# A change to a kernel

A Trainium2 kernel in raw Bass. Each change is traced through the code before it is run; then its result is given, and at the end why.

## The inputs

From the reference program:

~~~python
kernel_name = 'mk_seq_preln_d2_jaxref_r4_4d40c8'
~~~

The reference program's inputs, by name, type and shape:

~~~text
L0_attn_x: float32 [8, 512, 256]
L0_attn_wq: float32 [256, 256]
L0_attn_bq: float32 [256]
L0_attn_wk: float32 [256, 256]
L0_attn_bk: float32 [256]
L0_attn_wv: float32 [256, 256]
L0_attn_bv: float32 [256]
L0_attn_wo: float32 [256, 256]
L0_attn_bo: float32 [256]
L0_attn_cos: float32 [800, 16]
L0_attn_sin: float32 [800, 16]
L0_ffn_router_weight: float32 [256, 8]
L0_ffn_w1: float32 [8, 256, 704]
L0_ffn_w2: float32 [8, 352, 256]
L1_attn_ln_g: float32 [256]
L1_attn_ln_b: float32 [256]
L1_attn_W_in: float32 [1024, 256]
L1_attn_conv_w: float32 [512, 1, 4]
L1_attn_conv_b: float32 [512]
L1_attn_W_x: float32 [48, 512]
L1_attn_W_dt: float32 [512, 16]
L1_attn_b_dt: float32 [512]
L1_attn_A_log: float32 [512, 16]
L1_attn_Dp: float32 [512]
L1_attn_W_out: float32 [256, 512]
L1_ffn_gate_W: float32 [256, 8]
L1_ffn_gate_b: float32 [8]
L1_ffn_expert_W: float32 [8, 256, 256]
L1_ffn_expert_b: float32 [8, 256]
~~~

## The kernel

This version passes the check below. Parts that the changes do not touch are left out, as marked.

~~~python
from contextlib import ExitStack
import numpy as np
import concourse.bass as bass
from concourse import mybir
ALU = mybir.AluOpType
ACT = mybir.ActivationFunctionType
AX = mybir.AxisListType
F32 = mybir.dt.float32
F32R = mybir.dt.float32r
P = 128
D = 256
NB, T = 8, 512
NT = NB * T // P
NH = 16
DK = D // NH
NJ = D // DK
SCALE = DK ** -0.5
HEADS = (0, 2, 1, 3)
def wait(eng, sem, value):
    if not isinstance(value, int) or value > 0:
        eng.wait_ge(sem, value)
def attention_phase(nc, all_sems, A, x_out):
    with ExitStack() as ctx:
        sb = lambda name, shape, dt=F32: ctx.enter_context(nc.sbuf_tensor("at_" + name, shape, dt))
        sem = lambda name: all_sems("at_" + name)
        x_in = A["x"]
        ident = sb("ident", [P, P])
        cosb, sinb, signb = (sb(n, [P, D]) for n in ("cosb", "sinb", "signb"))
        cols = sb("cols", [P, 11])
        bqk = sb("bqk", [P, 4])
        wraw = sb("wraw", [P, 2, 2, D])
        wrot = sb("wrot", [P, 2, D])
        w_hi = sb("w_hi", [P, 2, 2, D], F32R)
        w_lo = sb("w_lo", [P, 2, 2, D], F32R)
# ... lines 35 to 38 left out
        eps = sb("eps", [P, 1])
        xin = sb("xin", [P, 4, D])
        stats = sb("stats", [P, 6])
# ... lines 42 to 53 stand in the diff
        mx = sb("mx", [P, 2, 16])
        nm = sb("nm", [4, 512])
        nm_parts = sb("nm_parts", [4, 2, 512], F32R)
        probs = sb("probs", [P, 4, 4, 512])
        oc = sb("oc", [P, 512])
        sums = sb("sums", [P, 512])
# ... lines 60 to 66 stand in the diff
        o_ps = ctx.enter_context(nc.psum_tensor("at_o_ps", [P, 512], F32))
        f_ps = ctx.enter_context(nc.psum_tensor("at_f_ps", [P, 512], F32))
        w_in, wprep, const_set = sem("w_in"), sem("wprep"), sem("const_set")
        x_loaded = [sem(f"x_loaded{r}") for r in range(4)]
        stats_done, aggr_done = sem("stats_done"), sem("aggr_done")
        ln_done, rsq_done = sem("ln_done"), sem("rsq_done")
        pool_chain = sem("pool_chain")
# ... lines 74 to 80 stand in the diff
        mT_ready, nm_made, nm_hi_ready, nm_ready, nm_stored, nm_rows = (sem(n) for n in ("mT_ready", "nm_made", "nm_hi_ready", "nm_ready", "nm_stored", "nm_rows"))
# ... lines 82 to 90 stand in the diff
                first = [(ident, A["ident"]), (cosb, A["cosb"]), (sinb, A["sinb"]), (signb, A["signb"]),
                         (cols, A["at_cols"]), (wv, A["wvT"].rearrange("(k c) e -> c k e", k=2)),
                         (bvt, A["bvt"]), (wo, A["wo_pad"]), (bo, A["bo_rep"])]
                for dst, src in first:
                    sp.dma_start(dst[tuple(slice(None) for _ in dst.shape)], src).then_inc(w_in, 16)
                for m in range(2):
                    if m:
                        sp.wait_ge(wprep, 5)
                    for v, n in enumerate((("wqT", "wqTs"), ("wkT", "wkTs"))[m]):
                        sp.dma_start(wraw[:, v, :, :], A[n].rearrange("(k c) e -> c k e", k=2)).then_inc(w_in, 16)
                def load_stack(u):
                    r, n = u % 4, u // 4
# ... lines 103 to 114 stand in the diff
                    wait(sp, nm_rows, 32 * (u - 3))
                    sp.dma_start(nscr[r].rearrange("s h (c n) -> c (s h) n", c=4),
                                 nm_parts[:, :, :].bitcast(F32).rearrange("c s (h n) -> c (s h) n", h=4)).then_inc(nm_stored, 16)
                    sp.wait_ge(nm_stored, 16 * (u + 1))
                    for half in range(2):
# ... lines 120 to 146 stand in the diff
                        n = t // 4
                        wait(sp, x_stored, 16 * (n - 1))
                        sp.dma_start(xo[:, n % 2, :, :], x_in[n * 4 * P:(n + 1) * 4 * P, :].rearrange("(k p) c -> p k c", p=P)).then_inc(xo_loaded, 16)
                sp.wait_ge(x_stored, 16 * NB)
            @block.gpsimd
            def _(pool):
                fills = [(eps[:, :], 1e-5), (vau[:, :, :, :, :], 1.0), (qst[:, :, :, :].bitcast(F32), 0.0)]
                fills += [(kst[a:a + 32, :, :, :].bitcast(F32), v) for a, v in ((0, 0.0), (32, 1.0), (64, 0.0), (96, 1.0))]
                for n, (dst, value) in enumerate(fills):
                    wait(pool, const_set, n)
                    pool.memset(dst, value).then_inc(const_set, 1)
                def chain(ins, count):
# ... lines 159 to 189 stand in the diff
                        chain(pool.tensor_tensor(a, y, y, ALU.mult), 5 * u + 1)
                        chain(pool.tensor_tensor(b, v, eps[:, :], ALU.add), 5 * u + 2)
                        chain(pool.tensor_tensor(a, a, b, ALU.mult), 5 * u + 3)
                        chain(pool.tensor_scalar(a, a, -0.5, 1.5, ALU.mult, ALU.add), 5 * u + 4)
                        chain(pool.tensor_tensor(y, y, a, ALU.mult), 5 * u + 5)
                    if t % 4 == 3 and tile(t) is not None:
                        n = t // 4
                        pool.wait_ge(xo_loaded, 16 * (n + 1))
                        bo_all = bo[:, :].unsqueeze(1).broadcast_to([P, 4, D])
                        pool.tensor_tensor(xo[:, n % 2, :, :], xo[:, n % 2, :, :], bo_all, ALU.add).then_inc(xo_biased, 1)
            @block.scalar
            def _(act):
# ... lines 202 to 208 left out
                for t in SLOTS:
                    for k in range(16):
                        if tile(t) is not None:
                            exp(t, k)
                        if k == 3 and (u := tile(t - 1)) is not None:
                            act.wait_ge(pv_done, 4 * u + 4)
                            wait(act, oT_ready, u)
                            act.activation(oc[:, :], o_ps[:, :], ACT.Copy).then_inc(oc_ready, 1)
                        if k == 5 and (u := tile(t + 1)) is not None:
                            act.wait_ge(mT_ready, u + 1)
                            wait(act, nm_ready, u)
                            act.activation(nm[:, :], f_ps[0:4, :], ACT.Copy, scale=-1.0).then_inc(nm_made, 1)
                        if k == 8 and (u := tile(t - 1)) is not None:
                            act.wait_ge(sums_ready, u + 1)
                            act.activation(rsum[:, 0, :], sums[:, :], ACT.Ln).then_inc(lsum_done, 1)
                        if k == 9 and (u := tile(t - 1)) is not None:
# ... lines 225 to 242 stand in the diff
                def link(ins):
                    done[0] += 1
                    ins.then_inc(wprep, 1)
                    dve.wait_ge(wprep, done[0])
                dve.wait_ge(w_in, 16 * 11)
                link(dve.tensor_tensor(sinb[:, :], sinb[:, :], signb[:, :], ALU.mult))
                for m in range(2):
                    if m:
                        dve.wait_ge(w_in, 16 * 13)
                    for kt in range(2):
                        link(dve.tensor_tensor(wraw[:, 1, kt, :], wraw[:, 1, kt, :], sinb[:, :], ALU.mult)) if kt == 0 else \
                            dve.tensor_tensor(wraw[:, 1, kt, :], wraw[:, 1, kt, :], sinb[:, :], ALU.mult).then_inc(wprep, 1)
                    done[0] += 1
                    cos2 = cosb[:, :].unsqueeze(1).broadcast_to([P, 2, D])
                    dve.wait_ge(wprep, done[0])
                    link(dve.tensor_tensor(wrot[:, :, :], wraw[:, 0, :, :], cos2, ALU.mult))
                    link(dve.tensor_tensor(wrot[:, :, :], wrot[:, :, :], wraw[:, 1, :, :], ALU.add))
                    link(dve.tensor_copy(w_hi[:, m, :, :], wrot[:, :, :]))
                    link(dve.tensor_tensor(w_lo[:, m, :, :], wrot[:, :, :], w_hi[:, m, :, :], ALU.subtract))
                link(dve.tensor_tensor(cols[:, 9:10], cols[:, 9:10], cols[:, 10:11], ALU.mult))
                link(dve.tensor_scalar(cols[:, 4:8], cols[:, 4:8], cols[:, 9:10], None, ALU.mult))
                link(dve.tensor_scalar(bqk[:, :], cols[:, 0:4], cols[:, 8:9], None, ALU.mult))
                link(dve.tensor_tensor(bqk[:, :], bqk[:, :], cols[:, 4:8], ALU.add))
                dve.wait_ge(const_set, 7)
                def max_pair(u, m):
                    if u is None:
                        return
                    dve.wait_ge(s_ready, 8 * u + m + 1)
                    if m == 0:
                        wait(dve, mT_ready, u - 1)
                    h, c = m // 4, m % 4
                    out = mx[:, u % 2, :].rearrange("p (s h c) -> p s h c", s=2, c=4)[:, :, h, c]
                    dve.tensor_reduce(out, s_ps[:, m % 2, :, :], AX.X, ALU.max).then_inc(max_done, 1)
                for t in SLOTS:
                    ahead = tile(t + 2)
                    if (p := tile(t - 6)) is not None:
                        n, a = p // 4, p % 4
                        dve.wait_ge(xo_biased, n + 1)
# ... lines 281 to 293 stand in the diff
                    max_pair(ahead, 2)
                    if (u := tile(t - 1)) is not None:
# ... lines 296 to 319 stand in the diff
            def _(pe):
                pe.wait_ge(w_in, 16 * 13)
                pe.wait_ge(wprep, 17)
                pe.wait_ge(const_set, 7)
                def of_head(stack, r, h, rows, chunk=None):
                    half = slice(64 * (h // 2), 64 * (h // 2) + rows)
                    return stack[half, r, h % 2, :] if chunk is None else stack[half, r, h % 2, chunk * P:(chunk + 1) * P]
# ... lines 327 to 332 left out
                def scores(u, m):
                    if m == 0:
                        pe.wait_ge(stack_ready[u % 4], 192 * (u // 4 + 1))
# ... lines 336 to 340 left out
                def values(t, c):
                    pe.wait_ge(exp_done, 16 * t + 4 * c + 4)
                    if c == 0:
                        wait(pe, oc_ready, t)
                        pe.wait_ge(v_ready, t + 1)
# ... lines 346 to 348 left out
                def maxima_T(u):
                    pe.wait_ge(max_done, 8 * u + 8)
# ... lines 351 to 377 stand in the diff
                    pe.wait_ge(oT_ready, 4 * n + 4)
# ... lines 379 to 385 stand in the diff
                            scores_T(t, k)
                        if k % 2 and (u := tile(t + 2)) is not None:
                            scores(u, k // 2)
                        if k == 2 and (u := tile(t - 1)) is not None:
# ... lines 390 to 412 stand in the diff
    def begin(self, n):
        self.base, self.count = n * self.per_batch, 0
# ... lines 415 to 422 left out
def batch_slots(eng, slot):
    slot(-1, 1, (0, 0))
    slot(0, 0, (1, 1))
    with eng.Fori(0, (NB - 2) // 2) as i:
        slot(2 * i + 1, 1, (2 * i + 2, 0))
        slot(2 * i + 2, 0, (2 * i + 3, 1))
    slot(NB - 1, 1, None)
def dve_normalise(dve, steps, passed, x, xn, stats, mv, rs, eps, var_ready, rs_ready, xn_ready, n, part):
# ... lines 431 to 439 left out
    else:
# ... lines 441 to 443 left out
        steps(dve.tensor_scalar(b, v, eps, None, ALU.add))
        steps(dve.tensor_tensor(a, a, b, ALU.mult))
        steps(dve.tensor_scalar(a, a, -0.5, 1.5, ALU.mult, ALU.add))
        steps(dve.tensor_tensor(rs[:, 3, :], y, a, ALU.mult))
        for k in range(4):
            last = dve.tensor_scalar(xn[:, k, :], x[:, k, :], mv[:, k, 0:1], rs[:, 3, k:k + 1], ALU.subtract, ALU.mult)
        last.then_inc(xn_ready, 1)
def dve_top2(dve, steps, p, order, work, small, both=True):
    bc = lambda s: s.unsqueeze(2).broadcast_to([P, 4, 8])
    m, m1, c = work[:, 0], work[:, 1], work[:, 2]
    steps(dve.tensor_reduce(small[:, 0, :], p, AX.X, ALU.add))
# ... lines 455 to 457 left out
    for r, mask in enumerate((m, m1)):
# ... lines 459 to 463 left out
        if r == 0:
            left = work[:, 3]
            steps(dve.scalar_tensor_tensor(left, mask, -2.0, p, ALU.mult, ALU.add))
    if not both:
        return m, m1
    steps(dve.tensor_tensor(m, m, m1, ALU.add))
    return m
def moe_swiglu_phase(nc, sem, A, x_in, x_out):
    E, F = 8, 352
    FT = [(0, 128), (128, 128), (256, 96)]
    SLOTS = 2 * NT + E
    STRIDE = 6
    N_STEPS = 4 + 3 + 5 + 1 + 14 + 1
    with ExitStack() as ctx:
        sb = lambda name, shape, dt=F32: ctx.enter_context(nc.sbuf_tensor("m0_" + name, shape, dt))
        ident = sb("ident", [P, P])
# ... lines 480 to 484 left out
        steps_of = sb("steps_of", [P, NT])
        slot_no = sb("slot_no", [1, SLOTS])
        eps = sb("eps", [P, 1])
        x = sb("x", [P, 2, 4, D])
        xn = sb("xn", [P, 2, 4, D])
        stats, mv, rs = sb("stats", [P, 4, 6]), sb("mv", [P, 4, 2]), sb("rs", [P, 4, 4])
        xT = sb("xT", [P, 2, T])
        work, small = sb("work", [P, 4, 4, E]), sb("small", [P, 4, 4])
        route = sb("route", [P, 3, 4, E])
        both = sb("both", [P, 4, E])
        routes = sb("routes", [P, 5, NT, E])
        upto = sb("upto", [P, E, NT])
        cmp = sb("cmp", [P, E, NT])
        ends, starts, ntiles = (sb(q, [P, E]) for q in ("ends", "starts", "ntiles"))
        row = sb("row", [P, NT, E])
        scr2 = sb("scr2", [P, NT, E])
        pos_f, pos = sb("pos_f", [P, NT, 2]), sb("pos", [P, NT, 2], mybir.dt.int32)
        prob = sb("prob", [P, NT, 2])
        expert_f, expert = sb("expert_f", [1, SLOTS]), sb("expert", [1, SLOTS], mybir.dt.int32)
        lcmp = sb("lcmp", [1, SLOTS, E])
# ... lines 505 to 507 left out
        xs = xn
# ... lines 509 to 513 left out
        xs_d = nc.dram_tensor("m0_xs_list", (SLOTS * P, D), F32, kind="Internal").ap()
        o_d = nc.dram_tensor("m0_o_list", (SLOTS * P, D), F32, kind="Internal").ap()
        xn_d = nc.dram_tensor("m0_xn_rows", (NB * T, D), F32, kind="Internal").ap()
        y_ps = ctx.enter_context(nc.psum_tensor("m0_y_ps", [P, 2, 2, 512], F32))
        f_ps = ctx.enter_context(nc.psum_tensor("m0_f_ps", [P, 2, T], F32))
        o_ps = ctx.enter_context(nc.psum_tensor("m0_o_ps", [P, 512], F32))
        r_ps = ctx.enter_context(nc.psum_tensor("m0_r_ps", [P, 512], F32))
        names = """const_in w_hi w_ready steps var_ready ln_ready rs_ready xn_ready xn_stored xT_ps xT_ready logits z_ready
                   exp_ready both_ready ranks routed const_set zeroed gsteps expert_set idx_ready
                   xs_ps hi_ready lo_ready y_ready silu_ready g_ready gT_ps gT_hi_ready gT_lo_ready o_ready o_copied half x_done x_stored"""
        S = {q: sem("m0_" + q) for q in names.split()}
# ... lines 525 to 544 left out
        def batches(eng, slot):
            slot(0, 0)
            slot(1, 1)
            with eng.Fori(1, NB // 2) as i:
                slot(2 * i, 0)
                slot(2 * i + 1, 1)
        def ahead_batches(eng, slot):
            slot(0, 0)
            slot(1, 1)
            with eng.Fori(1, NB // 2 - 1) as i:
# ... lines 555 to 561 left out
        with nc.Block() as block:
            @block.sync
            def _(sp):
                sp.dma_start(x[:, 0, :, :], x_in[0:T, :].rearrange("(k p) c -> p k c", p=P)).then_inc(x_loaded[0], 16)
                for dst, src in ((ident[:, :], A["ident"]), (rw[:, :, :], A["m0_rw"]), (order[:, :, :], A["order"]), (tri[:, :, :], A["tri"]),
                                 (steps_of[:, :], A["steps_of"]), (slot_no[:, :], A["slot_no"])):
                    sp.dma_start(dst, src).then_inc(S["const_in"], 16)
                sp.dma_start(x[:, 1, :, :], x_in[T:2 * T, :].rearrange("(k p) c -> p k c", p=P)).then_inc(x_loaded[1], 16)
                def slot(n, b):
                    for j, (r, parts) in enumerate(pieces(n, b)):
                        wait(sp, S["w_ready"], 3 * n + j - 1)
                        for dst, src, _, _ in parts:
                            sp.dma_start(dst, src).then_inc(w_in[r], 16)
                    sp.wait_ge(S["xn_ready"], n + 1)
                    sp.dma_start(xn_d[bass.ds(n * T, T), :].rearrange("(k p) c -> p k c", p=P), xn[:, b, :, :]).then_inc(S["xn_stored"], 16)
# ... lines 577 to 586 left out
                sp.wait_ge(S["xn_stored"], 16 * NB)
                sp.wait_ge(S["zeroed"], 16 * (SLOTS // 4))
            @block.gpsimd
            def _(pool):
                pool.memset(eps[:, :], 1e-5).then_inc(S["const_set"], 1)
                pool.memset(rows_b[:, :, :], 0.0).then_inc(S["const_set"], 1)
                def slot(n, b):
                    for j, (r, parts) in enumerate(pieces(n, b)):
                        pool.wait_ge(S["w_hi"], 3 * n + j + 1)
# ... lines 596 to 600 left out
            def _(act):
                act.preload_act_table_set("natural_log_exp_and_others")
                act.wait_ge(S["const_set"], 1)
                def split(n, b, j):
                    r, parts = list(pieces(n, b))[j]
# ... lines 606 to 609 left out
                    last.then_inc(S["w_hi"], 1)
                def slot(n, b):
# ... lines 612 to 618 left out
                    act.activation(xT[:, :, :], f_ps[:, :, :], ACT.Copy).then_inc(S["xT_ready"], 1)
# ... lines 620 to 625 left out
            def _(dve):
                steps = Steps(dve, S["steps"], N_STEPS)
                dve.wait_ge(S["const_in"], 16 * 6)
                def slot(n, b):
# ... lines 630 to 642 left out
                    dve.tensor_tensor(route[:, 0, :, :], z_in, small[:, 0, :].unsqueeze(2).broadcast_to([P, 4, E]), ALU.subtract).then_inc(S["z_ready"], 1)
                    dve.wait_ge(S["exp_ready"], n + 1)
                    first, second = dve_top2(dve, steps, route[:, 0, :, :], order[:, :, :], work, small, both=False)
# ... lines 646 to 648 left out
                    dve.tensor_tensor(both[:, :, :], first, second, ALU.add).then_inc(S["both_ready"], 1)
# ... lines 650 to 658 left out
            def _(pe):
                pe.wait_ge(S["const_in"], 16 * 6)
                def slot(n, b):
# ... lines 662 to 667 left out
                    pe.wait_ge(S["xT_ready"], n + 1)
# ... lines 669 to 707 left out
        with nc.Block() as block:
            @block.sync
            def _(sp):
                def slot(n, b):
                    if not is_int(n) or n > 1:
                        sp.wait_ge(scattered[b], 8 * parity_count(n, b) - 128)
                    sp.dma_start(xn[:, b, :, :], xn_d[bass.ds(n * T, T), :].rearrange("(k p) c -> p k c", p=P)).then_inc(xs_loaded[b], 16)
# ... lines 715 to 724 left out
            def _(pool):
                def slot(n, b):
# ... lines 727 to 730 left out
                    for k in range(4):
                        for c in range(2):
                            pool.indirect_dma_start(xs_d, bass.IndirectOffsetOnAxis(ap=idx[:, b, k, c:c + 1], axis=0), xn[:, b, k, :], None).then_inc(scattered[b], 16)
                batches(pool, slot)
                for r in range(2):
                    pool.wait_ge(scattered[r], 64 * NB)
        with nc.Block() as block:
# ... lines 738 to 745 left out
            def tile(t, lag):
                t = t + lag
                return None if is_int(t) and not 0 <= t < SLOTS else t
# ... lines 749 to 755 left out
            def _(sp):
# ... lines 757 to 764 left out
                for r in range(2):
                    sp.wait_ge(o_stored[r], 16 * (SLOTS // 2))
            @block.scalar
            def _(act):
                def slot(t, r, k=None):
                    if (q := tile(t, 1)) is not None:
                        act.wait_ge(S["xs_ps"], q + 1)
                        wait(act, S["y_ready"], q - 1)
                        act.activation(xsT_hi[:, 1 - r, :, :], f_ps[:, 0, 0:2 * P].rearrange("p (k t) -> p k t", k=2), ACT.Copy).then_inc(S["hi_ready"], 1)
# ... lines 774 to 777 left out
                    if (q := tile(t, -1)) is not None:
# ... lines 779 to 781 left out
                        act.activation(gT_hi[0:96, 1 - r, 2, :], gT_in(2, 3), ACT.Copy).then_inc(S["gT_hi_ready"], 1)
                slots(act, slot)
            @block.vector
            def _(dve):
                def slot(t, r, k=None):
                    if (q := tile(t, 1)) is not None:
                        dve.wait_ge(S["hi_ready"], q + 1)
                        dve.tensor_tensor(xsT_lo[:, 1 - r, :, :], f_ps[:, 0, 0:2 * P].rearrange("p (k t) -> p k t", k=2), xsT_hi[:, 1 - r, :, :],
                                          ALU.subtract).then_inc(S["lo_ready"], 1)
# ... lines 791 to 793 left out
                    if (q := tile(t, -1)) is not None:
                        dve.wait_ge(S["gT_hi_ready"], q + 1)
                        dve.tensor_tensor(gT_lo[:, 1 - r, 0:2, :], gT_in(0, 2), gT_hi[:, 1 - r, 0:2, :], ALU.subtract)
                        dve.tensor_tensor(gT_lo[0:96, 1 - r, 2, :], gT_in(2, 3), gT_hi[0:96, 1 - r, 2, :], ALU.subtract).then_inc(S["gT_lo_ready"], 1)
# ... lines 798 to 804 left out
            def _(pe):
# ... lines 806 to 809 left out
                def slot(t, r, k=None):
# ... lines 811 to 819 left out
                    if (q := tile(t, 0)) is not None:
# ... lines 821 to 823 left out
                        for half in range(2):
                            parts = [(xt, w, kt) for kt in range(2) for xt, w in ((xsT_hi, w1_hi), (xsT_lo, w1_hi), (xsT_hi, w1_lo))]
# ... lines 826 to 835 left out
                    if (q := tile(t, -2)) is not None:
# ... lines 837 to 839 left out
                        parts = [(gg, w, f) for f in range(3) for gg, w in ((gT_hi, w2_hi), (gT_lo, w2_hi), (gT_hi, w2_lo))]
# ... lines 841 to 846 left out
        with nc.Block() as block:
            rows_in = [[xn[:, 0], xn[:, 1]], [xT[:, :, :].rearrange("p k (a c) -> p (k a) c", a=2), rows_b]]
            @block.sync
            def _(sp):
# ... lines 851 to 861 left out
                sp.wait_ge(S["x_stored"], 16 * NB)
            @block.gpsimd
            def _(pool):
                def slot(n, b):
                    pool.wait_ge(S["idx_ready"], NB + n + 1)
# ... lines 867 to 876 left out
            def _(dve):
# ... lines 878 to 884 left out
                def add(n, b):
                    dve.wait_ge(tiles_loaded[b], 16 * (SLOTS // 2) + parity_count(n, b))
                    dve.wait_ge(gathered[b], 8 * parity_count(n, b))
                    dve.wait_ge(S["idx_ready"], NB + n + 1)
                    for c in range(2):
                        for k in range(4):
                            ins = dve.scalar_tensor_tensor(x[:, b, k, :], rows_in[b][c][:, k, :], pr[:, b, k, c:c + 1], x[:, b, k, :], ALU.mult, ALU.add)
                        if c == 0:
                            ins.then_inc(S["half"], 1)
                            dve.wait_ge(S["half"], n + 1)
# ... lines 895 to 901 left out
def moe_linear_phase(nc, sem, A, x_in, x_out):
    E, PAIRS = 8, 4
    DVE_AT, ACT_AT, PE_AT, LOW_AT = (3, 5, 10, 11), (4, 9, 11, 15), (9, 11, 15), 10
    N_STEPS = 4 + 3 + 5 + 3 + 15 + 4
    with ExitStack() as ctx:
        sb = lambda name, shape, dt=F32: ctx.enter_context(nc.sbuf_tensor("m1_" + name, shape, dt))
        ident = sb("ident", [P, P])
        w_hi, w_lo = (sb(f"w_{s}", [P, PAIRS, 2, 2 * D], F32R) for s in ("hi", "lo"))
# ... lines 910 to 916 left out
        xn = sb("xn", [P, 4, D])
        stats, mv, rs = sb("stats", [P, 4, 6]), sb("mv", [P, 4, 2]), sb("rs", [P, 4, 4])
        xT = sb("xT", [P, 2, T])
        xT_hi, xT_lo = (sb(f"xT_{s}", [P, 2, 2, T], F32R) for s in ("hi", "lo"))
# ... lines 921 to 926 left out
        f_ps = ctx.enter_context(nc.psum_tensor("m1_f_ps", [P, 2, T], F32))
# ... lines 928 to 937 left out
        def low(pool, n, b):
            pool.wait_ge(xT_ready, n + 1)
            pool.wait_ge(xT_hi_ready, n + 1)
            if not isinstance(n, int) or n > 1:
                pool.wait_ge(o_ready, UNITS * (n - 1))
            pool.tensor_tensor(xT_lo[:, b, :, :], xT[:, :, :], xT_hi[:, b, :, :], ALU.subtract).then_inc(xT_lo_ready, 1)
        with nc.Block() as block:
            @block.sync
            def _(sp):
                sp.dma_start(x[:, 0, :, :], x_in[0:T, :].rearrange("(k p) c -> p k c", p=P)).then_inc(x_loaded[0], 16)
                for dst, src in ((ident[:, :], A["ident"]), (gw[:, :, :], A["m1_gw"]), (gb[:, :], A["m1_gb"]), (eb[:, :], A["m1_eb"]),
                                 (order[:, :, :], A["order"])):
                    sp.dma_start(dst, src).then_inc(const_in, 16)
# ... lines 951 to 966 left out
                sp.wait_ge(x_stored, 16 * NB)
            @block.gpsimd
            def _(pool):
                pool.memset(eps[:, :], 1e-5).then_inc(const_set, 1)
                low(pool, 0, 0)
                for e in range(PAIRS):
                    pool.wait_ge(w_hi_s, e + 1)
                    pool.tensor_tensor(w_lo[:, e, :, :], raw[:, e, :, :], w_hi[:, e, :, :], ALU.subtract).then_inc(w_ready, 1)
                def add_odd(n, b, u):
                    k, e = u // PAIRS, u % PAIRS
                    for j in (e - 1, e):
                        if j > 0:
# ... lines 979 to 981 left out
                            pool.tensor_tensor(odd[:, k, :], odd[:, k, :], odd_in[:, j - 1, :], ALU.add).then_inc(odd_added, 1)
                    if e == PAIRS - 1:
                        pool.wait_ge(odd_added, q + 1)
                        pool.wait_ge(acc_done, UNITS // 2 * n + 2 * (k + 1))
                        pool.tensor_tensor(x[:, b, k, :], x[:, b, k, :], odd[:, k, :], ALU.add).then_inc(tile_done, 1)
# ... lines 987 to 996 left out
            def _(act):
                act.preload_act_table_set("natural_log_exp_and_others")
                act.wait_ge(const_set, 1)
                def before(n, b, part):
# ... lines 1001 to 1006 left out
                    if part == 1:
                        act.wait_ge(xT_ps, n + 1)
                        wait(act, xT_lo_ready, n)
# ... lines 1010 to 1012 left out
                        act.activation(xT[:, :, :], f_ps[:, :, :], ACT.Copy).then_inc(xT_ready, 1)
                        act.activation(xT_hi[:, b, :, :], f_ps[:, :, :], ACT.Copy).then_inc(xT_hi_ready, 1)
# ... lines 1015 to 1017 left out
                    if part == 3:
# ... lines 1019 to 1021 left out
                        act.activation(combT[:, b, :], f_ps[0:E, 0, :], ACT.Copy).then_inc(combT_ready, 1)
# ... lines 1023 to 1035 left out
                def slot(n, b, following):
                    if isinstance(n, int) and n < 0:
                        for part in range(3):
                            before(0, 0, part)
                        for e in range(PAIRS):
                            if e == 0:
                                act.wait_ge(w_in, 16 * PAIRS)
                            act.activation(w_hi[:, e, :, :], raw[:, e, :, :], ACT.Copy).then_inc(w_hi_s, 1)
# ... lines 1044 to 1053 left out
            def _(dve):
                steps = Steps(dve, steps_s, N_STEPS)
                dve.wait_ge(const_in, 80)
                def before(n, b, part):
# ... lines 1058 to 1065 left out
                    if part == 2:
# ... lines 1067 to 1072 left out
                        dve.tensor_tensor(p[:, :, :], p[:, :, :], bc(small[:, 0, :]), ALU.subtract).then_inc(z_ready, 1)
# ... lines 1074 to 1084 left out
                def accumulate(n, b, u):
# ... lines 1086 to 1088 left out
                    if u % PAIRS == 0 and k % 2 == 0:
                        dve.wait_ge(b_ready, 2 * n + k // 2 + 1)
                        dve.tensor_tensor(x[:, b, k:k + 2, :], b_ps[:, k // 2, :].rearrange("p (a c) -> p a c", a=2), x[:, b, k:k + 2, :],
                                          ALU.add).then_inc(b_added, 1)
# ... lines 1093 to 1117 left out
            def _(pe):
                pe.wait_ge(const_in, 80)
                def before(n, b, part):
# ... lines 1121 to 1127 left out
                    if part == 1:
                        pe.wait_ge(xT_hi_ready, n + 1)
# ... lines 1130 to 1138 left out
                def slot(n, b, following):
# ... lines 1140 to 1143 left out
                    pe.wait_ge(xT_lo_ready, n + 1)
                    pe.wait_ge(combT_ready, n + 1)
                    for u in range(UNITS):
# ... lines 1147 to 1159 left out
                        parts = [(xt, w, kt) for kt in range(2) for xt, w in ((xT_hi, w_hi), (xT_lo, w_hi), (xT_hi, w_lo))]
# ... lines 1161 to 1167 left out
DS, DTR = 16, 16
ND = DI // P
# ... lines 1170 to 1182 left out
def mamba_phase(nc, sem, A, x_in, x_out):
    with ExitStack() as ctx:
        sb = lambda name, shape, dt=F32: ctx.enter_context(nc.sbuf_tensor("mb_" + name, shape, dt))
        ident = sb("ident", [P, P])
# ... lines 1187 to 1197 left out
        xn = sb("xn", [P, 4, D])
# ... lines 1199 to 1213 left out
        scr = nc.dram_tensor("mb_scr", (2, 2 * DS, T), F32, kind="Internal").ap()
# ... lines 1215 to 1217 left out
        f_ps = ctx.enter_context(nc.psum_tensor("mb_f_ps", [P, 2, T], F32))
# ... lines 1219 to 1222 left out
        S = {q: sem("mb_" + q) for q in names.split()}
# ... lines 1224 to 1235 left out
        def fill(n, kind, i):
# ... lines 1237 to 1241 left out
            if isinstance(n, int):
                parts = [before(m) for m in range(-1, n)] + [before(n, at)]
                return bank, sum(p[0] for p in parts), sum(p[1] for p in parts) + 1
            parts = [before(-1), before(0), before(1, at)]
# ... lines 1246 to 1253 left out
        def slots(eng, unit, run, lag=0, end=None):
            every = range(ND * NP)
            def slot(n, b, _):
                first = isinstance(n, int) and n < 0
# ... lines 1258 to 1279 left out
        with nc.Block() as block:
# ... lines 1281 to 1342 left out
            def _(act):
# ... lines 1344 to 1366 left out
                def run(kind, i, n, m, b):
                    if kind in ("z", "tr", "xi", "conv", "dt", "dt0"):
                        bank, used, ready = fill(n, kind, i)
# ... lines 1370 to 1427 left out
            def _(dve):
# ... lines 1429 to 1466 left out
                def run(kind, i, n, m, b):
                    if kind in ("out", "tr"):
                        bank, used, ready = fill(n, kind, i)
# ... lines 1470 to 1512 left out
            def _(pe):
# ... lines 1514 to 1531 left out
                def run(kind, i, n, m, b):
# ... lines 1533 to 1543 left out
                    bank, used, ready = fill(n, kind, i)
                    out = f_ps[:, bank, :]
                    wait(pe, f_used[bank], used)
                    if kind == "out":
                        pe.wait_ge(S["y_lo_ready"], ND * m + ND)
                        for a in range(2):
                            tok = slice((2 * i + a) * P, (2 * i + a + 1) * P)
                            parts = [(yy, w, d) for d in range(ND) for yy, w in ((y_hi, wo_hi), (y_lo, wo_hi), (y_hi, wo_lo))]
                            for c, (yy, w, d) in enumerate(parts):
                                last = pe.matmul(out[:, a * D:(a + 1) * D], yy[:, d, tok], w[:, d, :], start=(c == 0), stop=(c == 3 * ND - 1))
                    elif kind in ("xi", "z"):
# ... lines 1555 to 1558 left out
                        parts = [(w, h, kt) for kt in range(2) for w, h in ((wi_hi, hT_hi), (wi_lo, hT_hi), (wi_hi, hT_lo))]
# ... lines 1560 to 1581 left out
def four_phases(nc, A, x4):
    x1, x2, x3 = (nc.dram_tensor(f"x{i}", (NB * T, D), F32, kind="Internal").ap() for i in (1, 2, 3))
    passed = nc.alloc_semaphore(name="passed")
    phases = ((attention_phase, (x1,)), (moe_swiglu_phase, (x1, x2)), (mamba_phase, (x2, x3)), (moe_linear_phase, (x3, x4)))
    for phase, ends in phases:
        used = []
        def sem(name):
            if name == "passed":
                return passed
            used.append(nc.alloc_semaphore(name=name))
            return used[-1]
# ... lines 1593 to 1646 left out
~~~

## The check

Each version is built for the chip and then run in the instruction-level simulator with its race detector on. The run must end, and the outputs must be finite and agree with the reference within bounds. A version can fail by a data race, a semaphore race, a deadlock, NaN or inf, wrong values, a read of memory that it has not written, or a refusal by the build. The simulator fills memory that was never written with NaN and refuses most reads of bytes that still belong to an earlier tile.

## Change 1, to the kernel above

~~~diff
--- before.py
+++ after.py
@@ -42,12 +42,12 @@
         mv = sb("mv", [P, 4, 2])
         rs = sb("rs", [P, 4, 4])
         xn = sb("xn", [P, D])
-        xT = sb("xT", [P, 4, 2, P])
-        xT_hi = sb("xT_hi", [P, 2, P], F32R)
-        xT_lo = sb("xT_lo", [P, 2, P], F32R)
-        qk = sb("qk", [P, 4, P])
-        qk_hi = sb("qk_hi", [P, 4, P], F32R)
-        qk_lo = sb("qk_lo", [P, 4, P], F32R)
+        xT = sb("xT", [P, 4, 2, T])
+        xT_hi = sb("xT_hi", [P, 2, 2, T], F32R)
+        xT_lo = sb("xT_lo", [P, 2, 2, T], F32R)
+        qk = sb("qk", [P, 2, T])
+        qk_hi = sb("qk_hi", [P, 2, T], F32R)
+        qk_lo = sb("qk_lo", [P, 2, T], F32R)
         qst = sb("qst", [P, 4, 2, 512], F32R)
         kst = sb("kst", [P, 4, 2, 512], F32R)
         vau = sb("vau", [P, 4, 4, 4, 32])
@@ -60,7 +60,7 @@
         rsum = sb("rsum", [P, 2, 512])
         oT = sb("oT", [P, 2, 4, 512])
         xo = sb("xo", [P, 2, 4, D])
-        scr = nc.dram_tensor("at_scr", (4, 2, 2, DK, 4, NJ, 32), F32, kind="Internal").ap()
+        scr = nc.dram_tensor("at_scr", (2, 2, 2, DK, NH, NJ, 32), F32, kind="Internal").ap()
         nscr = nc.dram_tensor("at_nscr", (4, 2, 4, 512), F32, kind="Internal").ap()
         s_ps = ctx.enter_context(nc.psum_tensor("at_s_ps", [P, 2, 2, 512], F32))
         t_ps = ctx.enter_context(nc.psum_tensor("at_t_ps", [P, 2, 512], F32))
@@ -74,7 +74,7 @@
         xn_ready = sem("xn_ready")
         xT_ps_ready, xT_ready, xT_hi_ready, xT_lo_ready = (sem(n) for n in ("xT_ps_ready", "xT_ready", "xT_hi_ready", "xT_lo_ready"))
         qk_ps_ready, qk_ready, qk_hi_ready, qk_lo_ready = (sem(n) for n in ("qk_ps_ready", "qk_ready", "qk_hi_ready", "qk_lo_ready"))
-        scr_written = sem("scr_written")
+        scr_written = [[sem(f"scr_written{n}{b}") for b in range(2)] for n in range(2)]
         stack_ready = [sem(f"stack_ready{r}") for r in range(4)]
         v_ps_ready, v_ready = sem("v_ps_ready"), sem("v_ready")
         s_ready, max_done = sem("s_ready"), sem("max_done")
@@ -82,9 +82,12 @@
         t_ready, exp_done, pv_done = sem("t_ready"), sem("exp_done"), sem("pv_done")
         oc_ready, sums_ready, lsum_done, rsum_ready, oT_ready = (sem(n) for n in ("oc_ready", "sums_ready", "lsum_done", "rsum_ready", "oT_ready"))
         xo_loaded, xo_biased, wo_ready, xo_ready, x_stored = (sem(n) for n in ("xo_loaded", "xo_biased", "wo_ready", "xo_ready", "x_stored"))
-        SLOTS = range(-8, NT + 6)
+        SLOTS = range(-15, NT + 6)
         def tile(t):
             return t if 0 <= t < NT else None
+        def chunk(t):
+            q = t + 8
+            return q if 0 <= q < 4 * NB else None
         with nc.Block() as block:
             @block.sync
             def _(sp):
@@ -103,12 +106,13 @@
                     if u == 0:
                         sp.wait_ge(const_set, 7)
                     wait(sp, t_ready, 16 * (u - 3))
-                    sp.wait_ge(scr_written, 128 * (u + 1))
+                    for b in range(2):
+                        sp.wait_ge(scr_written[n % 2][b], 64 * (n // 2 + 1))
                     for kind, m, st, at in ((0, 0, qst, 0), (0, 0, qst, 32), (0, 1, kst, 0), (0, 1, kst, 16), (1, 0, qst, 16), (1, 1, kst, 32)):
                         for half in range(2):
                             row = 64 * half + at
                             sp.dma_start(st[row:row + 16, r, :, :].bitcast(F32).rearrange("d h n -> d (h n)"),
-                                         scr[r, kind, m, :, 2 * half:2 * half + 2].rearrange("d h j k -> d (h j k)")).then_inc(stack_ready[r], 16)
+                                         scr[n % 2, kind, m, :, 4 * r + 2 * half:4 * r + 2 * half + 2].rearrange("d h j k -> d (h j k)")).then_inc(stack_ready[r], 16)
                 def load_maxima(u):
                     r = u % 4
                     sp.wait_ge(nm_ready, u + 1)
@@ -120,27 +124,29 @@
                         at = 64 * half + 48
                         sp.dma_start(qst[at:at + 2, r, :, :].bitcast(F32).rearrange("s h n -> s (h n)"),
                                      nscr[r, :, 2 * half:2 * half + 2].rearrange("s h n -> s (h n)")).then_inc(nm_rows, 16)
-                def write_scratch(u):
-                    r, n = u % 4, u // 4
-                    wait(sp, stack_ready[r], 192 * n)
-                    for kind, src, ready in ((0, qk_hi, qk_hi_ready), (1, qk_lo, qk_lo_ready)):
-                        sp.wait_ge(ready, u + 1)
-                        for a in range(4):
-                            to = scr[r, kind, a // 2, :, :, 8 * (a % 2):8 * (a % 2) + 8, :].rearrange("d h j k -> j d h k")
-                            sp.dma_start(to, src[:, a, :].bitcast(F32)).then_inc(scr_written, 16)
+                def write_scratch(q):
+                    n, a = q // 4, q % 4
+                    if a == 0:
+                        for r in range(4):
+                            wait(sp, stack_ready[r], 192 * (n - 1))
+                    to = lambda kind: scr[n % 2, kind, a // 2, :, :, 8 * (a % 2):8 * (a % 2) + 8, :].rearrange("d h j k -> j d h k")
+                    sp.wait_ge(qk_hi_ready, q + 1)
+                    sp.dma_start(to(0), qk_hi[:, q % 2, :].bitcast(F32)).then_inc(scr_written[n % 2][a % 2], 16)
+                    sp.wait_ge(qk_lo_ready, q + 1)
+                    sp.dma_start(to(1), qk_lo[:, q % 2, :].bitcast(F32)).then_inc(scr_written[n % 2][a % 2], 16)
                 def store(n):
                     sp.wait_ge(xo_ready, 4 * (n + 1))
                     sp.dma_start(x_out[n * 4 * P:(n + 1) * 4 * P, :].rearrange("(k p) c -> p k c", p=P), xo[:, n % 2, :, :]).then_inc(x_stored, 16)
                 for t in SLOTS:
                     if (u := tile(t + 3)) is not None:
                         load_stack(u)
-                    if (u := tile(t + 8)) is not None:
+                    if (u := tile(t + 15)) is not None:
                         wait(sp, xn_ready, u - 3)
                         sp.dma_start(xin[:, u % 4, :], x_in[u * P:(u + 1) * P, :]).then_inc(x_loaded[u % 4], 16)
                     if (u := tile(t + 1)) is not None:
                         load_maxima(u)
-                    if (u := tile(t + 4)) is not None:
-                        write_scratch(u)
+                    if (q := chunk(t)) is not None:
+                        write_scratch(q)
                     if t % 4 == 1 and t >= 9:
                         store((t - 9) // 4)
                     if t % 4 == 2 and tile(t) is not None:
@@ -159,31 +165,33 @@
                     ins.then_inc(pool_chain, 1)
                     pool.wait_ge(pool_chain, count)
                 for t in SLOTS:
-                    if (u := tile(t + 4)) is not None:
+                    if (u := tile(t + 11)) is not None:
+                        n, cols_u = u // 4, slice((u % 4) * P, (u % 4 + 1) * P)
                         pool.wait_ge(xT_ready, u + 1)
-                        wait(pool, qk_ps_ready, u)
-                        pool.tensor_copy(xT_hi[:, :, :], xT[:, u % 4, :, :]).then_inc(xT_hi_ready, 1)
+                        wait(pool, qk_ps_ready, 4 * (n - 1))
+                        pool.tensor_copy(xT_hi[:, n % 2, :, cols_u], xT[:, n % 4, :, cols_u]).then_inc(xT_hi_ready, 1)
                         pool.wait_ge(xT_hi_ready, u + 1)
-                        pool.tensor_tensor(xT_lo[:, :, :], xT[:, u % 4, :, :], xT_hi[:, :, :], ALU.subtract).then_inc(xT_lo_ready, 1)
+                        pool.tensor_tensor(xT_lo[:, n % 2, :, cols_u], xT[:, n % 4, :, cols_u], xT_hi[:, n % 2, :, cols_u], ALU.subtract).then_inc(xT_lo_ready, 1)
                     if (u := tile(t + 1)) is not None:
                         pool.wait_ge(nm_made, u + 1)
                         wait(pool, nm_stored, 16 * u)
                         pool.tensor_copy(nm_parts[:, 0, :], nm[:, :]).then_inc(nm_hi_ready, 1)
                         pool.wait_ge(nm_hi_ready, u + 1)
                         pool.tensor_tensor(nm_parts[:, 1, :], nm[:, :], nm_parts[:, 0, :], ALU.subtract).then_inc(nm_ready, 1)
-                    if (u := tile(t + 4)) is not None:
-                        pool.wait_ge(qk_ready, u + 1)
-                        wait(pool, scr_written, 128 * u)
-                        pool.tensor_copy(qk_hi[:, :, :], qk[:, :, :]).then_inc(qk_hi_ready, 1)
-                        pool.wait_ge(qk_hi_ready, u + 1)
-                        pool.tensor_tensor(qk_lo[:, :, :], qk[:, :, :], qk_hi[:, :, :], ALU.subtract).then_inc(qk_lo_ready, 1)
+                    if (q := chunk(t)) is not None:
+                        b = q % 2
+                        pool.wait_ge(qk_ready, q + 1)
+                        wait(pool, scr_written[(q - 2) // 4 % 2][b], 64 * ((q - 2) // 8) + 32 * ((q - 2) % 4 // 2 + 1) if q > 1 else 0)
+                        pool.tensor_copy(qk_hi[:, b, :], qk[:, b, :]).then_inc(qk_hi_ready, 1)
+                        pool.wait_ge(qk_hi_ready, q + 1)
+                        pool.tensor_tensor(qk_lo[:, b, :], qk[:, b, :], qk_hi[:, b, :], ALU.subtract).then_inc(qk_lo_ready, 1)
                     if (u := tile(t - 1)) is not None:
                         n, r = u // 4, u % 4
                         pool.wait_ge(rsum_ready, u + 1)
                         wait(pool, wo_ready, 4 * (n - 1))
                         pool.tensor_tensor(oT[:, n % 2, r, :].rearrange("p (k j) -> p j k", j=NJ), oc[:, :].rearrange("p (j k) -> p j k", j=NJ),
                                            rsum[:, 1, :].rearrange("p (j k) -> p j k", j=NJ), ALU.mult).then_inc(oT_ready, 1)
-                    if (u := tile(t + 7)) is not None:
+                    if (u := tile(t + 14)) is not None:
                         p = u % 4
                         pool.wait_ge(rsq_done, u + 1)
                         y, v, a, b = rs[:, p, 1:2], mv[:, p, 1:2], rs[:, p, 2:3], rs[:, p, 3:4]
@@ -225,18 +233,19 @@
                             act.wait_ge(lsum_done, u + 1)
                             wait(act, oT_ready, u)
                             act.activation(rsum[:, 1, :], rsum[:, 0, :], ACT.Exp, scale=-1.0).then_inc(rsum_ready, 1)
-                        if k == 11 and (u := tile(t + 7)) is not None:
+                        if k == 11 and (u := tile(t + 14)) is not None:
                             act.wait_ge(aggr_done, u + 1)
                             wait(act, xn_ready, u - 3)
                             act.activation(rs[:, u % 4, 0:1], mv[:, u % 4, 1:2], ACT.Ln, bias=eps[:, :]).then_inc(ln_done, 1)
-                        if k == 12 and (u := tile(t + 7)) is not None:
+                        if k == 12 and (u := tile(t + 14)) is not None:
                             act.wait_ge(ln_done, u + 1)
                             act.activation(rs[:, u % 4, 1:2], rs[:, u % 4, 0:1], ACT.Exp, scale=-0.5).then_inc(rsq_done, 1)
-                        if k == 13 and (u := tile(t + 5)) is not None:
+                        if k == 13 and (u := tile(t + 12)) is not None:
                             act.wait_ge(xT_ps_ready, u + 1)
-                            wait(act, xT_lo_ready, u - 3)
-                            wait(act, v_ps_ready, u - 3)
-                            act.activation(xT[:, u % 4, :, :], f_ps[:, 0:2 * P].rearrange("p (k t) -> p k t", k=2), ACT.Copy).then_inc(xT_ready, 1)
+                            wait(act, xT_lo_ready, u - 15)
+                            wait(act, v_ps_ready, u - 15)
+                            act.activation(xT[:, u // 4 % 4, :, (u % 4) * P:(u % 4 + 1) * P], f_ps[:, 256:512].rearrange("p (k t) -> p k t", k=2),
+                                           ACT.Copy).then_inc(xT_ready, 1)
             @block.vector
             def _(dve):
                 done = [0]
@@ -281,13 +290,13 @@
                         dve.wait_ge(wo_ready, p + 1)
                         dve.tensor_tensor(xo[:, n % 2, a, :], f_ps[:, 0:D], xo[:, n % 2, a, :], ALU.add).then_inc(xo_ready, 1)
                     max_pair(ahead, 0)
-                    if (u := tile(t + 5)) is not None:
+                    if (u := tile(t + 12)) is not None:
                         dve.wait_ge(pool_chain, 5 * u + 5)
                         wait(dve, xT_ps_ready, u)
                         dve.tensor_scalar(xn[:, :], xin[:, u % 4, :], mv[:, u % 4, 0:1], rs[:, u % 4, 1:2],
                                           ALU.subtract, ALU.mult).then_inc(xn_ready, 1)
                     max_pair(ahead, 1)
-                    if (u := tile(t + 7)) is not None:
+                    if (u := tile(t + 14)) is not None:
                         dve.wait_ge(x_loaded[u % 4], 16 * (u // 4 + 1))
                         wait(dve, aggr_done, u)
                         dve.bn_stats(stats[:, :], xin[:, u % 4, :]).then_inc(stats_done, 1)
@@ -296,24 +305,23 @@
                         dve.wait_ge(oc_ready, u + 1)
                         wait(dve, lsum_done, u)
                         dve.stream_shuffle(sums[:, :], oc[:, :], [16 + q % 16 for q in range(32)]).then_inc(sums_ready, 1)
-                    if (u := tile(t + 7)) is not None:
+                    if (u := tile(t + 14)) is not None:
                         dve.wait_ge(stats_done, u + 1)
                         wait(dve, xn_ready, u - 3)
                         dve.bn_aggr(mv[:, u % 4, :], stats[:, :]).then_inc(aggr_done, 1)
                     max_pair(ahead, 3)
-                    if (u := tile(t + 4)) is not None:
-                        dve.wait_ge(qk_ps_ready, u + 1)
-                        wait(dve, qk_lo_ready, u)
-                        b_all = bqk[:, :].unsqueeze(2).broadcast_to([P, 4, P])
-                        dve.tensor_tensor(qk[:, :, :], f_ps[:, :].rearrange("p (a t) -> p a t", a=4), b_all, ALU.add).then_inc(qk_ready, 1)
+                    if (q := chunk(t)) is not None:
+                        dve.wait_ge(qk_ps_ready, q + 1)
+                        wait(dve, qk_lo_ready, q - 1)
+                        dve.tensor_scalar(qk[:, q % 2, :], f_ps[:, :], bqk[:, q % 4:q % 4 + 1], None, ALU.add).then_inc(qk_ready, 1)
                     max_pair(ahead, 4)
-                    max_pair(ahead, 5)
                     if (u := tile(t + 2)) is not None:
                         dve.wait_ge(v_ps_ready, u + 1)
                         wait(dve, pv_done, 4 * (u - 3))
                         v_in = f_ps[:, 0:256].rearrange("p (h c d) -> p h c d", h=4, d=DK)
                         v_b = bvt[:, :].rearrange("p (c d) -> p c d", d=DK).unsqueeze(1).broadcast_to([P, 4, 4, DK])
                         dve.tensor_tensor(vau[:, u % 4, :, :, 0:DK], v_in, v_b, ALU.add).then_inc(v_ready, 1)
+                    max_pair(ahead, 5)
                     max_pair(ahead, 6)
                     max_pair(ahead, 7)
             @block.tensor
@@ -351,27 +359,26 @@
                     for h in range(4):
                         last = pe.transpose(f_ps[0:4, h * P:(h + 1) * P], mx[:, u % 2, 4 * h:4 * h + 4], ident[:, :])
                     last.then_inc(mT_ready, 1)
-                def queries_keys(u):
-                    pe.wait_ge(xT_lo_ready, u + 1)
-                    for a in range(4):
-                        m, et = a // 2, a % 2
-                        parts = [(wt, xt, kt) for kt in range(2) for wt, xt in ((w_hi, xT_hi), (w_lo, xT_hi), (w_hi, xT_lo))]
-                        for n3, (wt, xt, kt) in enumerate(parts):
-                            last = pe.matmul(f_ps[:, a * P:(a + 1) * P], wt[:, m, kt, et * P:(et + 1) * P], xt[:, kt, :],
-                                             start=(n3 == 0), stop=(n3 == 5))
+                def queries_keys(q):
+                    n, a = q // 4, q % 4
+                    m, et = a // 2, a % 2
+                    pe.wait_ge(xT_lo_ready, 4 * n + 4)
+                    parts = [(wt, xt, kt) for kt in range(2) for wt, xt in ((w_hi, xT_hi), (w_lo, xT_hi), (w_hi, xT_lo))]
+                    for n3, (wt, xt, kt) in enumerate(parts):
+                        last = pe.matmul(f_ps[:, :], wt[:, m, kt, et * P:(et + 1) * P], xt[:, n % 2, kt, :], start=(n3 == 0), stop=(n3 == 5))
                     last.then_inc(qk_ps_ready, 1)
                 def project_values(u):
                     for h in range(4):
                         for kt in range(2):
                             for jj in range(4):
                                 wv_j = wv[:, kt, :].rearrange("p (c j d) -> p j c d", c=4, j=4)[:, jj, :, :]
-                                last = pe.matmul(f_ps[32 * jj:32 * jj + 32, 64 * h:64 * h + 64], xT[:, u % 4, kt, 32 * h:32 * h + 32],
+                                last = pe.matmul(f_ps[32 * jj:32 * jj + 32, 64 * h:64 * h + 64], xT[:, u // 4 % 4, kt, u % 4 * P + 32 * h:u % 4 * P + 32 * h + 32],
                                                  wv_j, start=(kt == 0), stop=(kt == 1), skip_group_check=True)
                     last.then_inc(v_ps_ready, 1)
                 def tokens_T(u):
                     pe.wait_ge(xn_ready, u + 1)
                     for kt in range(2):
-                        last = pe.transpose(f_ps[:, kt * P:(kt + 1) * P], xn[:, kt * P:(kt + 1) * P], ident[:, :])
+                        last = pe.transpose(f_ps[:, (2 + kt) * P:(3 + kt) * P], xn[:, kt * P:(kt + 1) * P], ident[:, :])
                     last.then_inc(xT_ps_ready, 1)
                 def project_out(p):
                     n, a = p // 4, p % 4
@@ -379,7 +386,7 @@
                     for gg in range(4):
                         last = pe.matmul(f_ps[:, 0:D], oT[:, n % 2, gg, a * P:(a + 1) * P], wo[:, gg, :], start=(gg == 0), stop=(gg == 3))
                     last.then_inc(wo_ready, 1)
-                f_free = None
+                left_free = right_free = None
                 for t in SLOTS:
                     for k in range(16):
                         if tile(t) is not None:
@@ -390,23 +397,25 @@
                             values(u, 3)
                         if k in (6, 10, 14) and tile(t) is not None:
                             values(t, (k - 6) // 4)
-                        if k in (4, 7, 10, 12, 15) and f_free:
-                            pe.wait_ge(*f_free)
+                        if k in (4, 8, 10, 15) and left_free:
+                            pe.wait_ge(*left_free)
+                        if k in (4, 8, 12) and right_free:
+                            pe.wait_ge(*right_free)
                         if k == 4 and (u := tile(t + 1)) is not None:
                             maxima_T(u)
-                            f_free = nm_made, u + 1
-                        if k == 7 and (u := tile(t + 4)) is not None:
-                            queries_keys(u)
-                            f_free = qk_ready, u + 1
+                            left_free = right_free = nm_made, u + 1
+                        if k == 8 and (q := chunk(t)) is not None:
+                            queries_keys(q)
+                            left_free = right_free = qk_ready, q + 1
                         if k == 10 and (u := tile(t + 2)) is not None:
                             project_values(u)
-                            f_free = v_ready, u + 1
-                        if k == 12 and (u := tile(t + 5)) is not None:
+                            left_free = v_ready, u + 1
+                        if k == 12 and (u := tile(t + 12)) is not None:
                             tokens_T(u)
-                            f_free = xT_ready, u + 1
+                            right_free = xT_ready, u + 1
                         if k == 15 and (u := tile(t - 5)) is not None:
                             project_out(u)
-                            f_free = xo_ready, u + 1
+                            left_free = xo_ready, u + 1
 class Steps:
     def __init__(self, eng, sem, per_batch):
         self.eng, self.sem, self.per_batch = eng, sem, per_batch
~~~

### Trace

1. Hunks in order.
- `xT` becomes [P,4,2,T], `xT_hi/lo` [P,2,2,T], `qk`, `qk_hi/lo` [P,2,T].
- `scr` becomes two batch slots of 16 heads.
- `scr_written` becomes a 2×2 list.
- `SLOTS` starts at -15; new `chunk(t)` = t+8 for 0..31.
- `load_stack` waits on both `scr_written[n%2][b]` and reads heads `4r+2half`.
- `write_scratch(q)` issues two DMAs per chunk; x loads move to t+15.
- Pool: the xT split moves to t+11 with column slices, the qk split is per chunk, the rsqrt chain moves to t+14.
- ACT: Ln/Exp at t+14; the xT copy at t+12 reads `f_ps[:, 256:512]`.
- DVE: xn at t+12, stats at t+14, the qk bias as `tensor_scalar`; the vau add moves ahead of `max_pair(ahead, 5)`.
- PE: `queries_keys(q)` with N=512; `tokens_T` writes columns 256:512; `f_free` splits into `left_free` and `right_free`.

2. Space, bytes per partition. `xT` 16384 (was 4096), `xT_hi`+`xT_lo` 16384 (was 2048), `qk` trio 12288 (was 6144): growth 32768. Printed total: ident 512, cos/sin/sign 3072, cols+bqk+eps 64, wraw 4096, wrot 2048, w_hi/lo 8192, xin 4096, stats/mv/rs 120, xn 1024, xT group 32768, qk group 12288, qst/kst 32768, vau 8192, mx 128, nm 2048, nm_parts 4096, probs 32768, oc/sums 4096, rsum 4096, oT 16384, xo 8192. The sum is 181048, about 177 KiB. Lines 35 to 38 (`wv`, `bvt`, `wo`, `bo`) are left out; by their uses they add roughly 7.5 KiB, well under 208 KiB. PSUM is unchanged: s_ps 4 banks, t_ps 2, o_ps 1, f_ps 1.

3. Operands. The new matmul writes `f_ps[:, :]`, 512 fp32 columns, exactly one bank, with a contiguous 512-element moving operand. The DVE `tensor_scalar` has one PSUM input and a [P,1] fp32 pointer scalar. The scratch DMA destination `j d h k` is 8×16×16×32 = 65536 elements, equal to 128×512. All are legal.

4. `scr_written` counts. Per batch, `[n%2][b]` receives chunks a=b and a=b+2, two DMAs each: 64. `load_stack` waits for `64*(n//2+1)`: 64 for n=0 and 1, 256 for n=7. Can later increments meet that value? Batch n+2's writes follow `stack_ready[r] >= 192*(n+1)` on SP, so after batch n's stacks landed. The pool wait for q=2 is `[0][0] >= 32`, chunk 0's two DMAs; chunk 2's DMAs on the same semaphore need `qk_hi_ready >= 3`, which comes after that wait. For q=4: `[0][0] >= 64`. For q=31: q-2=29, `[1][1] >= 192+32 = 224`, three earlier odd batches plus chunk 29. Each value is met by one set of DMAs only.

5. SP timing. Chunk q=4n+3 is written in slot 4n-5 and `load_stack(4n)` runs in slot 4n-3, later in the stream. `write_scratch(4n)` in slot 4n-8 waits for stacks of batch n-2, whose last load (u=4n-5) is issued first in that same slot. No cycle arises.

6. xT rings. The ACT copy of tile u reuses the bytes of tile u-16, and `u - 15` on `xT_lo_ready` and `v_ps_ready` covers both readers. `project_values(u-16)` runs in slot u-18, the copy in slot u-12. The pool write of `xT_hi[:, n%2]` waits `qk_ps_ready >= 4*(n-1)`, all chunks of batch n-2. `queries_keys(4n)` in slot 4n-8 waits `xT_lo_ready >= 4n+4`; tile 4n+3 is split first thing in pool slot 4n-8, after `xT_ready` from ACT slot 4n-9. The same wait orders `project_values` behind the write of xT. The DVE write of `qk[:, q%2]` waits `qk_lo_ready >= q-1`, chunk q-2 finished.

7. `f_ps` is one bank. The Trainium skill, PSUM — Partial Sum Buffer, states that two engines on one bank and quadrant collide even at disjoint columns, so ordering must be by bank. Does the left/right split still keep PE writes apart from the readers? Slot t in steady state:
- k=4 `maxima_T`: waits both left (`xo_ready`) and right (`xT_ready` of the previous slot).
- k=8 `queries_keys`: waits `nm_made`.
- k=10 `project_values`: waits `left_free` = `qk_ready`, writes 0:256, sets `left_free = v_ready`; `right_free` stays `qk_ready`.
- k=12 `tokens_T`: waits only `right_free` = `qk_ready`, then `xn_ready`, and writes 256:512.
- k=15 `project_out`: waits only `left_free` = `v_ready`, then `oT_ready`, and writes 0:256.

8. Test at k=12. The DVE vau add reads `f_ps[:, 0:256]` on all 128 partitions after `v_ps_ready >= u+1`. The first slot holding both is t=-2: `project_values(0)` and `tokens_T(10)`. Is there another wait ordering the transposes behind the vau add? `xn_ready >= 11` comes from a DVE instruction earlier in slot -2 than the vau add. `values` needs `tile(t)`, absent at t=-2, and later waits `v_ready >= t+1`, two tiles behind. `scores` at k=11 is m=5; its waits on lines 336 to 340 are left out. In the DVE stream `max_pair(ahead, 3)` and `max_pair(ahead, 4)` precede the vau add, and `max_pair(ahead, 5)` follows it. The `max_pair(ahead, 5)` needs `s_ready` from scores m=5 itself, so no wait at k≤11 can name a DVE instruction after the vau add without deadlock. The vau add is therefore released by `v_ps_ready` while PE goes on into two transposes on the same bank. Nothing orders the two in either direction.

9. The ACT copy of 256:512 waits on `xT_ps_ready` and on counts fifteen tiles back, so in t=-2 it is also unordered against the DVE read of 0:256 in that bank.

10. Test at k=15. `project_out(p)` writes 0:256 from t=5 on, while ACT may read 256:512 after `xT_ps_ready`. Here `values(t, 2)` at k=14 waits `exp_done >= 16t+12`, which is exp k=11, before ACT's k=13 copy. `scores_T` at k=15 may wait on an exp, but lines 327 to 332 are left out, so this pair stays open. It comes later than step 8.

11. Bytes and bits. The halves are disjoint, so no byte is read while written. The `kt` groups of `project_values` have all been issued on PE before `tokens_T`, and matmuls finish in program order per the Trainium skill, TensorE: Matmul & The Clock Gate, so a cleared written-bit harms no open group. Early slots -12 to -3 hold only `tokens_T` and `queries_keys`; k=8 waits `right_free` = `xT_ready` and k=12 waits `qk_ready`, which orders them fully.

12. Weighing. Space, semaphore counts and rings close. The open fault is the unordered pair on the `f_ps` bank: the PE transposes of `tokens_T(10)` against the DVE read for `vau` of tile 0, in slot -2, lacking a wait on every schedule and repeating through slot 19. The ACT–DVE pair follows directly, and the k=15 pair is only possible. The forecast is a data race reported as a PSUM bank conflict.

Verdict before the run: it fails with a data race (chance of passing: 12 in 100).

### Result

The version failed with a data race.

~~~text
PsumBankConflict: PSUM bank conflict (core 0): DVE READ(at_f_ps) and the earlier PE WRITE(at_f_ps) both use PSUM bank 7, partitions 0-31, and nothing orders them: the earlier instruction is PE instruction #108 and engine DVE is only synchronized with PE instructions through #104.
Prior Instruction I-5469 :  PE Matmult out=[dt.float32@at_f_ps_set+384:[[512, 128], [1, 128]]] in=[dt.float32@at_ident_set:[[128, 128], [1, 128]], dt.float32@at_xn_set+128:[[256, 128], [1, 128]]] start_tensor_calc=True stop_tensor_calc=True is_transpose=True tile_size=(128, 128) tile_position=(0, 0)  update:S[at_xT_ps_ready]++1
Current Instruction I-4213 : DVE TensorTensor wait:S[at_v_ps_ready]>=1 out=[dt.float32@at_vau_set:[[2048, 128], [32, 16], [1, 16]]] in=[dt.float32@at_f_ps_set:[[512, 128], [1, 256]], dt.float32@at_bvt_set:[[64, 128], [0, 4], [1, 64]]] op=AluOpType.add  update:S[at_v_ready]++1
~~~

## Trying a fix

Step 8 found this pair: PE instruction #108 is a `tokens_T` transpose, while DVE's vau add waits only for `at_v_ps_ready` and knows PE through #104. Both halves share bank 7, so k=12 must wait for `left_free`, and k=15, the same slip from step 10, for `right_free`.

~~~diff
--- before.py
+++ after.py
@@ -398,7 +398,7 @@
                         if k in (6, 10, 14) and tile(t) is not None:
                             values(t, (k - 6) // 4)
-                        if k in (4, 8, 10, 15) and left_free:
+                        if k in (4, 8, 10, 12, 15) and left_free:
                             pe.wait_ge(*left_free)
-                        if k in (4, 8, 12) and right_free:
+                        if k in (4, 8, 12, 15) and right_free:
                             pe.wait_ge(*right_free)
                         if k == 4 and (u := tile(t + 1)) is not None:
~~~

PE now passes k=12 only after the `v_ready` count and k=15 only after the `xT_ready` count, which also orders the ACT and DVE reads through PE. The new risk is deadlock: the vau add needs only scores up to m=4, issued at k=9, and the ACT copy at k=13 should need nothing from PE beyond k=13. Both waits look satisfiable. A fault hidden in left-out lines or in another ring remains possible but less likely. Chance of passing: 87 in 100.

The patched version passed the check.

The run confirms that no fault is left that the check sees; the patched version was not run on a chip. The patch cures the fault by ordering the bank's users. It gives up overlap between the halves and keeps the rest. The `k=15` line was not tested alone: step 10 left its need open. "PE now passes k=12 only after the `v_ready` count" is false before slot -2 and after slot 29, where `project_values` does not run; for `k=15` and `xT_ready` it is false before slot -12 and after slot 19. The `vau` add also waits on `pv_done`.

## Why change 1 failed

The deciding rule is in the Trainium skill, PSUM — Partial Sum Buffer: two engines on one bank and quadrant collide even at disjoint columns. `at_f_ps` is one such bank, and the change guards it by column half. Before the change the single `f_free` made k=12 wait on `v_ready`.

On a chip an overlap would raise `PSUM_COLLISION` and could give `vau` wrong data, by that page; not run.

The trace in hindsight. Step 8 decided it, on step 7's listing of what k=12 waits for. One detail is false: step 11 has k=12 wait on `qk_ready` in all of slots -12 to -3, but `queries_keys` first runs in slot -8, so neither k=8 nor k=12 has a free-wait in slot -12, and k=12 waits on the previous slot's `xT_ready` in slots -11 to -9; those slots are ordered all the same. Step 8 did not see the waits inside `scores` and argued around them from DVE order; the message shows that nothing hidden orders the pair. Step 2 estimated the four left-out tensors; the build went through, so space is settled. Step 10 rested on left-out lines of `scores_T`. In the patched version k=12 orders step 9's ACT–DVE pair and k=15 orders step 10's, so its pass does not show whether either would have been reported without those waits. It does bear out the counts and rings of steps 4 to 6 under the check.

To carry over. When a change splits one free-wait on a PSUM tensor into waits per column range, check whether the ranges share a 2 KiB bank and quadrant; if so, every PE write and every ACT or DVE access to that bank and quadrant must be ordered against the other engines' accesses, whatever the columns.
